# Graph layer, shared feed-forward network and top-1 routed experts, split fp32

A Trainium2 kernel in raw Bass, and a series of changes to it. Each change is traced through the code, then its result is given.

Pool, Act, DVE, PE and the DMA queues run separate instruction streams, ordered only by counting semaphores. Most fp32 operands are split into a high part (Act copies or loads) and a low part (DVE or Pool subtractions), and PE accumulates the products in eight PSUM banks. The first loop normalises 16 row tiles and projects them. Later quarters aggregate over the adjacency matrix, then run a gate and a shared feed-forward network in blocks whose `gel`, `gel_hi` and `gel_lo` buffers have two slots. Rows are then routed top-1, scattered to `sorted_x` and run through the experts, whose weights sit in the two slots of `ering`, laid over buffers of the earlier phases.

## The inputs

The reference program's inputs, by name, type and shape:

~~~text
x: float32 [2048, 256]
adj: float32 [2048, 2048]
L0_gnn_W: float32 [256, 256]
L0_gnn_b: float32 [256]
L0_ffn_gate_w: float32 [8, 256]
L0_ffn_w1: float32 [8, 1024, 256]
L0_ffn_w2: float32 [8, 256, 1024]
L0_ffn_w3: float32 [8, 1024, 256]
L0_ffn_sw1: float32 [1024, 256]
L0_ffn_sw2: float32 [256, 1024]
~~~

## The kernel

This version passes the check below. Parts that the changes do not touch are left out, as marked.

~~~python
from contextlib import ExitStack
import concourse.bass as bass
from concourse import mybir
F32 = mybir.dt.float32
F32R = mybir.dt.float32r
BF16 = mybir.dt.bfloat16
I32 = mybir.dt.int32
U32 = mybir.dt.uint32
ALU = mybir.AluOpType
ACT = mybir.ActivationFunctionType
AX_X = mybir.AxisListType.X
P = 128
BANK = 512
EPS = 1e-5
def gnn_moe(nc, x_in, adj_t, w_in, b_in, gate_t, experts, sw1_t, sw2_t, out):
    N, D = x_in.shape
    E = gate_t.shape[1]
    I = sw1_t.shape[1]
    NT = N // P
    KD = D // P
    NI = I // P
    QT = BANK // P
    NQ = NT // QT
    CJ = 2
    NC = NT // CJ
    RAW = 4
    TURN = NT - 4
    AR = 4
    HALF = 2 * P
    NB = 2 * NQ * NI
    STEPS = NT + E - 1
    WCOL = experts.shape[2]
    W2AT = 2 * KD * I
    EC = 12
    ECW = WCOL // EC
    ER = 4
    EP = [0, W2AT // 4, W2AT, WCOL]
    EUP = W2AT // ECW
    IH = I // BANK
    assert KD == 2 and IH == 2 and NT == NQ * QT and RAW % 2 == 0 and NC % RAW == 0
    ROW = D + 2
    sorted_x = nc.dram_tensor("sorted_x", (STEPS * P, ROW), F32, kind="Internal").ap()
    base = (nc.sbuf_base + 31) // 32 * 32
    top = [base]
    size = {F32: 4, F32R: 4, BF16: 2, I32: 4, U32: 4}
    def place(name, shape, dtype, at=None):
        n = size[dtype]
        for k in shape[1:]:
            n *= k
        n = (n + 31) // 32 * 32
        where = top if at is None else at
        t = nc.alloc_sbuf_tensor_at(name, shape, dtype, offset=where[0])
        where[0] += n
        assert where[0] <= nc.sbuf_usable_end, (name, where[0])
        return t
# ... lines 56 to 120 left out
    zero_at = [top[0]]
    eraw = place("eraw", [P, ER, ECW], F32)
    zeros = place("zeros", [P, ROW], F32, zero_at)
    front = [top[0]]
    ering = place("ering", [P, 2, 2, WCOL], F32R)
    zz = place("zz", [P, NT, 2, D], F32R, front)
    araw = place("araw", [P, RAW, CJ, BANK], F32, front)
    a_hi = place("a_hi", [P, AR, BANK], F32R, front)
    a_lo = place("a_lo", [P, AR, BANK], F32R, front)
    sw1_raw = place("sw1_raw", [P, KD, I], F32, front)
    sw2_raw = place("sw2_raw", [P, NI, D], F32, front)
    w_raw = place("w_raw", [P, KD, D], F32, front)
    w_hi = place("w_hi", [P, KD, D], F32R, front)
    w_lo = place("w_lo", [P, KD, D], F32R, front)
    bias = place("bias", [P, D], F32, front)
    agg_at = [front[0]]
    xnT_hi = place("xnT_hi", [P, 2, KD, P], F32R, front)
    xnT_lo = place("xnT_lo", [P, 2, KD, P], F32R, front)
    agg = place("agg", [P, QT, D], F32, agg_at)
    count = place("count", [P, 2, CJ, BANK], BF16, front)
    assert front[0] <= top[0], (front[0], top[0])
    LAST = (NQ - 2) * 2 * NI
    STD_AT, XF_AT, GATE_AT, RANKS_AT = 6, 10, 12, 15
    DVE_AT = 20
    with ExitStack() as ctx:
        bank = [ctx.enter_context(nc.psum_tensor(f"bank{i}", [P, BANK], F32)) for i in range(8)]
        def xf_bank(q, b):
            return bank[(0 if q == NQ - 1 else 4) + b]
        def logit_bank(q, b):
            return bank[(0 if q == NQ - 1 else 6) + b]
        def shared_bank(hq, k):
            return bank[(2 if hq > 2 * (NQ - 2) and hq % 2 else 6) + k]
        def sem(name):
            return ctx.enter_context(nc.semaphore(name))
# ... lines 155 to 160 left out
        pad_zeroed = sem("pad_zeroed")
        consts = sem("consts")
        pool_self = sem("pool_self")
        dve_consts = sem("dve_consts")
# ... lines 165 to 196 left out
        sh_lo = sem("sh_lo")
        sh_used = sem("sh_used")
        sh_free = sem("sh_free")
        hot_ok = sem("hot_ok")
        rank_ps = sem("rank_ps")
        routed = sem("routed")
        top1_ok = sem("top1_ok")
        exp_ok = sem("exp_ok")
        scattered = sem("scattered")
        ehi_loaded = [sem(f"ehi_loaded{h}") for h in range(3)]
        eraw_loaded = [sem(f"eraw_loaded{s}") for s in range(ER)]
        elo_ok = sem("elo_ok")
        xs_loaded = [sem(f"xs_loaded{s}") for s in range(2)]
        xsT_ps = sem("xsT_ps")
        xsT_hi_ok = sem("xsT_hi_ok")
        xsT_lo_ok = sem("xsT_lo_ok")
        up_ps = sem("up_ps")
        silu_ok = sem("silu_ok")
        hid_ok = sem("hid_ok")
        hidT_ps = sem("hidT_ps")
        hidT_hi_ok = sem("hidT_hi_ok")
        hidT_lo_ok = sem("hidT_lo_ok")
        steps_done = sem("steps_done")
        y_copied = sem("y_copied")
        y_ok = sem("y_ok")
# ... lines 222 to 225 left out
        def acc(it):
            return bank[it]
        def two_tiles(xfT, q, b):
            return xfT[:, q % 2, :, b * HALF:(b + 1) * HALF].rearrange("p k (t n) -> p t k n", t=2)
# ... lines 230 to 236 left out
            def chunk(q, c, n):
                if n is not None:
                    sp.wait_ge(adj_lo_ok, (n - RAW + 1) * CJ)
                    sp.wait_ge(adj_counted, (n - RAW + 1) * CJ)
                src = adj_t[c * CJ * P:(c + 1) * CJ * P, bass.ds(q * BANK, BANK)]
                sp.dma_start(araw[:, c % RAW, :, :], src.rearrange("(j p) i -> p j i", p=P)
                             ).then_inc(adj_loaded[c % RAW], 16)
# ... lines 244 to 257 left out
        def _(pool):
            selfs = [0]
            def then_wait(ins):
                selfs[0] += 1
                ins.then_inc(pool_self, 1)
                pool.wait_ge(pool_self, selfs[0])
            then_wait(pool.memset(ident[:], 0.0))
            pool.affine_select(out=ident[:], in_=ident[:], compare_op=ALU.not_equal, fill=1.0, base=0,
                               pattern=[[-1, P]], channel_multiplier=1).then_inc(consts, 1)
            then_wait(pool.memset(zeros[:], 0.0))
            pool.memset(zeros[:, D:D + 1], float(2 * NT * P)).then_inc(consts, 1)
            pool.iota(rows[:, :, D:D + 1], pattern=[[P, NT], [0, 1]], base=0, channel_multiplier=1,
                      allow_small_or_imprecise_dtypes=True).then_inc(consts, 1)
            then_wait(pool.memset(ones[:], 1.0))
            pool.affine_select(out=before[:], in_=ones[:], compare_op=ALU.is_gt, fill=0.0, base=0,
                               pattern=[[1, P]], channel_multiplier=-1).then_inc(consts, 1)
            then_wait(pool.memset(upto[:], 1.0))
            pool.affine_select(out=upto[:], in_=upto[:], compare_op=ALU.is_ge, fill=0.0, base=0,
                               pattern=[[1, E], [-1, E]], channel_multiplier=0).then_inc(consts, 1)
            pool.iota(e_less[:], pattern=[[0, NT], [1, E]], base=-E, channel_multiplier=0,
                      allow_small_or_imprecise_dtypes=True).then_inc(consts, 1)
            pool.iota(k128[:], pattern=[[0, E], [P, NT]], base=0, channel_multiplier=0,
                      allow_small_or_imprecise_dtypes=True).then_inc(consts, 1)
            pool.iota(s_iota[:], pattern=[[1, STEPS], [0, E]], base=0, channel_multiplier=0,
                      allow_small_or_imprecise_dtypes=True).then_inc(consts, 1)
            def adj_lows(q, first, last):
                for j in range(first, last):
                    adj_low(j % (RAW * CJ), q * NT + j)
            def adj_low(u, n):
                pool.wait_ge(adj_hi_ok, n + 1)
                pool.tensor_tensor(a_lo[:, u % AR, :], araw[:, u // CJ, u % CJ, :],
                                   a_hi[:, u % AR, :].bitcast(F32), ALU.subtract).then_inc(adj_lo_ok, 1)
            def first_lows():
                pool.wait_ge(bias_loaded, 16)
                for t in range(NT):
                    adj_low(t % (RAW * CJ), t)
                    pool.wait_ge(z_copied, t + 1)
                    pool.tensor_tensor(norm[:, t, :], norm[:, t, :], bias[:], ALU.add).then_inc(bias_added, 1)
            def shared_lows(first, n):
                def one(u, m):
                    pool.wait_ge(sh_hi, m + 1)
                    pool.tensor_tensor(gel_lo[:, u, :], gel[:, u, :], gel_hi[:, u, :].bitcast(F32),
                                       ALU.subtract).then_inc(sh_lo, 1)
                if n == 2:
                    for u in range(2):
                        one(u, first + u)
                else:
                    with pool.Fori(0, n // 2) as m:
                        for u in range(2):
                            one(u, m * 2 + (first + u))
            def expert_high(e, slot, h):
                src = experts[bass.ds(e, 1), :, :].rearrange("a p n -> (a p) n")
                pool.dma_start(ering[:, slot, 0, EP[h]:EP[h + 1]], src[:, EP[h]:EP[h + 1]]
                               ).then_inc(ehi_loaded[h], 16)
            def expert(e, slot, last=None):
                if last is not None:
                    pool.wait_ge(xsT_ps, last)
                expert_high(e, slot, 0)
                expert_high(e, slot, 1)
                for c in range(EC):
                    if c * ECW == EP[2] // 2:
                        if last is not None:
                            pool.wait_ge(steps_done, last)
                        expert_high(e, slot, 2)
                    if c * ECW in EP:
                        pool.wait_ge(ehi_loaded[EP.index(c * ECW)], e * 16 + 16)
                    pool.wait_ge(eraw_loaded[c % ER], (e * (EC // ER) + (c // ER + 1)) * 16)
                    pool.tensor_tensor(ering[:, slot, 1, c * ECW:(c + 1) * ECW], eraw[:, c % ER, :],
                                       ering[:, slot, 0, c * ECW:(c + 1) * ECW].bitcast(F32),
                                       ALU.subtract).then_inc(elo_ok, 1)
            first_lows()
            adj_lows(1, 0, AR)
            for q in range(1, NQ):
                adj_lows(q, AR, NT)
                shared_lows((q - 1) * 2 * NI, NI)
                if q < NQ - 1:
                    for j in range(AR):
                        adj_lows(q + 1, j, j + 1)
                        shared_lows((q - 1) * 2 * NI + NI + j * NI // AR, NI // AR)
            pool.wait_ge(agg_free, NT)
            for h in range(3):
                expert_high(0, 0, h)
            shared_lows(LAST + NI, DVE_AT - NI)
            pool.wait_ge(pad_zeroed, 16)
            pool.wait_ge(routed, 2)
            pool.wait_ge(top1_ok, 1)
            for t in range(NT):
                pool.indirect_dma_start(out=sorted_x, out_offset=bass.IndirectOffsetOnAxis(ap=pos[:, t:t + 1], axis=0),
                                        in_=rows[:, t, :], in_offset=None).then_inc(scattered, 16)
            pool.wait_ge(elo_ok, EC)
            expert(1, 1)
            with pool.Fori(1, E // 2) as pair:
                for u in range(2):
                    last = pool.value_load(end_i[0:1, bass.ds(pair * 2 + (u - 2), 1)], min_val=1, max_val=STEPS + 1)
                    expert(pair * 2 + u, u, last)
            pool.wait_ge(x2_stored, 16)
            pool.wait_ge(token_ok, 1)
            for s in range(STEPS):
                pool.wait_ge(y_ok, s + 1)
                pool.indirect_dma_start(out=out, out_offset=bass.IndirectOffsetOnAxis(ap=row_token[:, s:s + 1], axis=0),
                                        in_=y_rows[:, s, :], in_offset=None, bounds_check=NT * P - 1,
                                        oob_is_err=False, compute_op=ALU.add).then_inc(out_stored, 16)
            pool.wait_ge(out_stored, 16 * STEPS)
        @block.scalar
        def _(act):
# ... lines 363 to 368 left out
            def stds(k):
                act.wait_ge(var_ready, QT * (k + 1))
                act.activation(std[:], mv[:, :, 1], ACT.Sqrt, bias=eps[:, 0:1]).then_inc(std_ready, 1)
            def xn_high(t):
                act.wait_ge(xnT_ps, t + 1)
                if t >= 2:
                    act.wait_ge(z_ps, t - 1)
                act.activation(xnT_hi[:, t % 2], bank[4 + t % 2][:, 0:D].rearrange("p (k n) -> p k n", k=KD),
                               ACT.Copy).then_inc(xnT_hi_ok, 1)
            def z_high(t):
                act.wait_ge(z_ps, t + 1)
                act.activation(zz[:, t, 0, :], bank[6 + t % 2][:, 0:D], ACT.Copy).then_inc(z_hi_ok, 1)
                act.activation(norm[:, t, :], bank[6 + t % 2][:, 0:D], ACT.Copy).then_inc(z_copied, 1)
            def adj_high(u, loads, used):
                act.wait_ge(adj_loaded[u // CJ], loads * 16)
                if used is not None:
                    act.wait_ge(agg_tile, used)
                act.activation(a_hi[:, u % AR, :], araw[:, u // CJ, u % CJ, :], ACT.Copy).then_inc(adj_hi_ok, 1)
            act.wait_ge(dve_consts, 1)
            stds(0)
            act.wait_ge(consts, 1)
            act.activation(ident_r[:], ident[:], ACT.Copy).then_inc(split_hi, 1)
            act.wait_ge(w_loaded, 16)
            act.activation(w_hi[:], w_raw[:], ACT.Copy).then_inc(split_hi, 1)
            xn_high(0)
            act.wait_ge(consts, 2)
            act.dma_start(sorted_x.rearrange("(s p) d -> p s d", p=P),
                          zeros[:, :].rearrange("p (a d) -> p a d", a=1).to_broadcast([P, STEPS, ROW])
                          ).then_inc(pad_zeroed, 16)
            for t in range(NT):
                if t % QT == 2 and t // QT + 1 < NQ:
                    stds(t // QT + 1)
                if t + 1 < NT:
                    xn_high(t + 1)
                adj_high(t % (RAW * CJ), t // (RAW * CJ) + 1, t - AR + 1 if t >= AR else None)
                z_high(t)
            def adj_highs(q, first, last):
                for j in range(first, last):
                    n = q * NT + j
                    adj_high(n % (RAW * CJ), n // (RAW * CJ) + 1, n - AR + 1)
            def copy_sums(q):
                act.wait_ge(agg_sum, q + 1)
                for it in range(QT):
                    act.activation(agg[:, it, :], acc(it)[:, 0:D], ACT.Copy).then_inc(agg_copied, 1)
            def xfT_highs(q):
                for b in range(2):
                    act.wait_ge(xfT_ps, 2 * q + b + 1)
                    act.activation(two_tiles(xfT_hi, q, b),
                                   xf_bank(q, b)[:, :].rearrange("p (t k n) -> p t k n", t=2, k=KD),
                                   ACT.Copy).then_inc(xfT_hi_ok, 1)
            def shared_blocks(first, n):
                def one(u, m, early):
                    act.wait_ge(sh_ps, m + 1)
                    if not early:
                        act.wait_ge(sh_lo, m - 1)
                    act.activation(gel[:, u, :], bank[4 + u][:, 0:HALF], ACT.Gelu).then_inc(sh_gelu, 1)
                    act.wait_ge(sh_gelu, m + 1)
                    if not early:
                        act.wait_ge(sh_used, m - 1)
                    act.activation(gel_hi[:, u, :], gel[:, u, :], ACT.Copy).then_inc(sh_hi, 1)
                skip = 2 if first == 0 else 0
                for m in range(skip):
                    one(m, m, True)
                if n - skip == 2:
                    for u in range(2):
                        one(u, first + skip + u, False)
                else:
                    with act.Fori(0, (n - skip) // 2) as m:
                        for u in range(2):
                            one(u, m * 2 + (first + skip + u), False)
            def split_shared():
                act.wait_ge(gate_loaded, 16)
                act.wait_ge(dve_consts, 2)
                act.activation(gate_r[:, :, 0:E], gate_raw[:], ACT.Copy).then_inc(split_hi, 1)
                act.wait_ge(shared_loaded, 32)
                act.activation(sw1_hi[:], sw1_raw[:], ACT.Copy).then_inc(split_hi, 1)
                act.activation(sw2_r[:, :, 0, :], sw2_raw[:], ACT.Copy).then_inc(split_hi, 1)
            adj_highs(1, 0, AR)
            copy_sums(0)
            for q in range(1, NQ):
                if q == 1:
                    split_shared()
                adj_highs(q, AR, TURN)
                stds(NQ + q - 1)
                adj_highs(q, TURN, TURN + AR - 1)
                xfT_highs(q - 1)
                adj_highs(q, TURN + AR - 1, NT)
                copy_sums(q)
                if q < NQ - 1:
                    shared_blocks((q - 1) * 2 * NI, NI)
                    for j in range(AR):
                        adj_highs(q + 1, j, j + 1)
                        shared_blocks((q - 1) * 2 * NI + NI + j * NI // AR, NI // AR)
            shared_blocks(LAST, STD_AT)
            stds(2 * NQ - 1)
            shared_blocks(LAST + STD_AT, XF_AT - STD_AT)
            xfT_highs(NQ - 1)
            shared_blocks(LAST + XF_AT, 4 * NI - XF_AT)
            def load_rows(s, u, dep):
                if dep is not None:
                    act.wait_ge(xsT_ps, dep)
                act.dma_start(xs[:, u, :], sorted_x[bass.ds(s * P, P), 0:D]).then_inc(xs_loaded[u], 16)
            def rows_high(n):
                act.wait_ge(xsT_ps, n)
                act.activation(xsT_hi[:], bank[7][:, 0:D].rearrange("p (k n) -> p k n", k=KD), ACT.Copy
                               ).then_inc(xsT_hi_ok, 1)
            def silus(s):
                for h in range(IH):
                    act.wait_ge(up_ps, s * IH + (h + 1))
                    act.activation(sil[:, h * BANK:(h + 1) * BANK], bank[h][:, :], ACT.Silu).then_inc(silu_ok, 1)
            def y_copy(s):
                act.wait_ge(steps_done, s + 2)
                act.activation(y_rows[:, bass.ds(s, 1), :].rearrange("p a d -> p (a d)"), bank[6][:, 0:D],
                               ACT.Copy).then_inc(y_copied, 1)
            def hid_highs(s):
                for h in range(IH):
                    act.wait_ge(hidT_ps, s * IH + (h + 1))
                    act.activation(hidT_hi[:, h * 4:(h + 1) * 4, :],
                                   bank[4 + h][:, :].rearrange("p (k n) -> p k n", n=P), ACT.Copy
                                   ).then_inc(hidT_hi_ok, 1)
            def step(s, u):
                if not isinstance(s, int) or s + 2 < STEPS:
                    load_rows(s + 2, 1 - u, s + 1)
                silus(s)
                if not isinstance(s, int) or s + 1 < STEPS:
                    rows_high(s + 2)
                y_copy(s - 1)
                hid_highs(s)
# ... lines 497 to 503 left out
            act.wait_ge(meta_loaded, 16)
            act.activation(wt_e[:], meta[:, :, 1], ACT.Exp).then_inc(exp_ok, 1)
            silus(0)
            rows_high(2)
# ... lines 508 to 517 left out
        def _(dve):
            selfs = [0]
            def chained(ins):
                selfs[0] += 1
                ins.then_inc(dve_self, 1)
            def settle():
                dve.wait_ge(dve_self, selfs[0])
            dve.memset(eps[:], EPS).then_inc(dve_consts, 1)
            dve.memset(gate_r[:].bitcast(F32), 0.0).then_inc(dve_consts, 1)
            chained(dve.memset(scan[:], 0.0))
            def statistics(tiles_of, first, last):
                for i in range(first, last):
                    chained(dve.bn_stats(stats[:, i, :], resid[:, tiles_of[i], :]))
            def aggregates():
                settle()
                for i in range(QT):
                    dve.bn_aggr(mv[:, i, :], stats[:, i, :]).then_inc(var_ready, 1)
            def variances(tiles_of):
                statistics(tiles_of, 0, QT)
                aggregates()
            def normalize(k, tiles_of, first=0, last=QT):
                if first == 0:
                    dve.wait_ge(std_ready, k + 1)
                    chained(dve.reciprocal(rstd[:], std[:]))
                    settle()
                for i, t in list(enumerate(tiles_of))[first:last]:
                    dve.tensor_scalar(norm[:, t, :], resid[:, t, :], mv[:, i, 0:1], rstd[:, i:i + 1],
                                      ALU.subtract, ALU.mult).then_inc(ln_ready, 1)
            def group(q):
                return range(q * QT, (q + 1) * QT)
            def xn_low(t):
                dve.wait_ge(xnT_hi_ok, t + 1)
                dve.tensor_tensor(xnT_lo[:, t % 2], bank[4 + t % 2][:, 0:D].rearrange("p (k n) -> p k n", k=KD),
                                  xnT_hi[:, t % 2].bitcast(F32), ALU.subtract).then_inc(xnT_lo_ok, 1)
            def z_low(t):
                dve.wait_ge(z_hi_ok, t + 1)
                dve.wait_ge(z_copied, t + 1)
                dve.tensor_tensor(zz[:, t, 1, :], bank[6 + t % 2][:, 0:D], zz[:, t, 0, :].bitcast(F32),
                                  ALU.subtract).then_inc(z_ok, 1)
            def count_chunk(q, r, loads, n, first):
                dve.wait_ge(adj_loaded[r], loads * 16)
                into = count[:, q % 2, :, :]
                if first:
                    dve.tensor_scalar(into, araw[:, r, :, :], 0.0, None, ALU.not_equal).then_inc(adj_counted, CJ)
                else:
                    dve.wait_ge(adj_counted, n * CJ)
                    dve.scalar_tensor_tensor(into, araw[:, r, :, :], 0.0, into, ALU.not_equal, ALU.add
                                             ).then_inc(adj_counted, CJ)
# ... lines 566 to 569 left out
            dve.wait_ge(split_hi, 2)
            dve.tensor_tensor(w_lo[:], w_raw[:], w_hi[:].bitcast(F32), ALU.subtract).then_inc(split_lo, 1)
            xn_low(0)
            for t in range(NT):
# ... lines 574 to 576 left out
                if g < NQ and i == 0:
                    dve.wait_ge(x_loaded[g], 16)
                    dve.wait_ge(ln_ready, g * QT)
                if g < NQ and i < 2:
                    statistics(group(g), 2 * i, 2 * i + 2)
# ... lines 582 to 589 left out
            def split_shared():
                dve.wait_ge(split_hi, 3)
                dve.tensor_tensor(gate_r[:, :, E:2 * E], gate_raw[:], gate_r[:, :, 0:E].bitcast(F32),
                                  ALU.subtract).then_inc(split_lo, 1)
                dve.wait_ge(split_hi, 5)
                dve.tensor_tensor(sw1_lo[:], sw1_raw[:], sw1_hi[:].bitcast(F32), ALU.subtract
                                  ).then_inc(split_lo, 1)
                dve.tensor_tensor(sw2_r[:, :, 1, :], sw2_raw[:], sw2_r[:, :, 0, :].bitcast(F32),
                                  ALU.subtract).then_inc(split_lo, 1)
            def count_chunks(q, first, last):
                for c in range(first, last):
                    n = q * NC + c
                    count_chunk(q, c % RAW, n // RAW + 1, n, c == 0)
            def inverse_degree(q):
                dve.wait_ge(deg_ps, q + 1)
                chained(dve.tensor_scalar(deg[:], bank[5][:, 0:QT], 1.0, None, ALU.max))
                settle()
                dve.reciprocal(dinv2[:], deg[:]).then_inc(dinv_ok, 1)
# ... lines 608 to 623 left out
            def xfT_lows(q):
                for b in range(2):
                    dve.wait_ge(xfT_hi_ok, 2 * q + b + 1)
                    dve.tensor_tensor(two_tiles(xfT_lo, q, b),
                                      xf_bank(q, b)[:, :].rearrange("p (t k n) -> p t k n", t=2, k=KD),
                                      two_tiles(xfT_hi, q, b).bitcast(F32),
                                      ALU.subtract).then_inc(xfT_lo_ok, 1)
            def logits(q):
                def part(b, w):
                    return logit_bank(q, b)[:, :].rearrange("p (t n) -> p t n", t=2)[:, :, w * E:(w + 1) * E]
                dve.wait_ge(logit_ps, q + 1)
                for b in range(2):
                    chained(dve.tensor_copy(logit[:, q * QT + 2 * b:q * QT + 2 * b + 2, :], part(b, 1)))
                settle()
                for b in range(2):
                    at = logit[:, q * QT + 2 * b:q * QT + 2 * b + 2, :]
                    dve.tensor_tensor(at, part(b, 0), at, ALU.add).then_inc(logit_ok, 1)
            def add_shared(hq):
                dve.wait_ge(sh_used, (hq + 1) * NI)
                for k in range(2):
                    chained(dve.tensor_tensor(resid[:, hq * 2 + k, :], shared_bank(hq, k)[:, 0:D],
                                              resid[:, hq * 2 + k, :], ALU.add))
                settle()
                for k in range(2):
                    dve.tensor_tensor(resid[:, hq * 2 + k, :], shared_bank(hq, k)[:, D:2 * D],
                                      resid[:, hq * 2 + k, :], ALU.add).then_inc(sh_free, 1)
            inverse_degree(0)
            finish_gnn(0)
            for q in range(1, NQ):
                count_chunks(q, 0, RAW)
                if q > 1:
                    dve.wait_ge(ln_ready, NT + (q - 1) * QT)
                variances(group(q - 1))
                if q == 1:
# ... lines 658 to 662 left out
                logits(q - 1)
                finish_gnn(q)
                if q < NQ - 1:
                    add_shared(2 * (q - 1))
                    add_shared(2 * (q - 1) + 1)
            dve.wait_ge(ln_ready, NT + (NQ - 1) * QT)
            variances(group(NQ - 1))
            normalize(2 * NQ - 1, group(NQ - 1))
            xfT_lows(NQ - 1)
            add_shared(2 * (NQ - 2))
            logits(NQ - 1)
            dve.wait_ge(logit_ok, 2 * NQ)
            dve.wait_ge(consts, 8)
            def step(ins):
                chained(ins)
                settle()
            def over_e(ap):
                return ap.rearrange("p (t a) -> p t a", a=1).to_broadcast([P, NT, E])
            step(dve.tensor_reduce(top1[:], logit[:], AX_X, ALU.max))
            step(dve.tensor_tensor(hot[:], logit[:], over_e(top1[:]), ALU.is_equal))
            step(dve.tensor_tensor(r_a[:], hot[:], e_less[:], ALU.mult))
            step(dve.tensor_reduce(choice[:], r_a[:], AX_X, ALU.min))
            step(dve.tensor_tensor(hot[:], e_less[:], over_e(choice[:]), ALU.is_equal))
            dve.tensor_copy(hot_b[:], hot[:]).then_inc(hot_ok, 1)
            dve.tensor_tensor(rows[:, :, D + 1], top1[:], top1[:], ALU.subtract).then_inc(top1_ok, 1)
            dve.wait_ge(rank_ps, 1)
            ZT = NT // 2
            step(dve.tensor_copy(scan[:, 0, ZT:, :], bank[0][:, 0:NT * E].rearrange("p (t e) -> p t e", e=E)))
            step(dve.tensor_tensor(rank[:], bank[1][:, 0:NT * E].rearrange("p (t e) -> p t e", e=E),
                                   scan[:, 0, ZT:, :], ALU.subtract))
            a = 0
            for sh in (1, 2, 4, 8):
                step(dve.tensor_tensor(scan[:, 1 - a, ZT:, :], scan[:, a, ZT:, :],
                                       scan[:, a, ZT - sh:ZT - sh + NT, :], ALU.add))
                a = 1 - a
# ... lines 698 to 706 left out
            step(dve.tensor_tensor(r_a[:], scan[:, a, ZT:, :], rank[:], ALU.add))
            step(dve.tensor_scalar(ebase[:], ebase[:], float(P), None, ALU.mult))
            step(dve.tensor_tensor(r_a[:], r_a[:],
                                   ebase[:].rearrange("p (a e) -> p a e", a=1).to_broadcast([P, NT, E]), ALU.add))
# ... lines 711 to 713 left out
            step(dve.tensor_tensor(r_s[:], ends[:].rearrange("p (a e) -> p a e", a=1).to_broadcast([P, STEPS, E]),
                                   s_iota[:], ALU.is_le))
            step(dve.tensor_reduce(step_f[:], r_s[:], AX_X, ALU.add))
            step(dve.tensor_scalar(step_i[:], step_f[:], float(E - 1), None, ALU.min))
            step(dve.tensor_scalar(step_slot[:], step_i[:], 1, None, ALU.bitwise_and))
            step(dve.tensor_scalar(step_f[:], step_f[:], float(E - 1), float(EC), ALU.min, ALU.mult))
            step(dve.tensor_scalar(step_chunks[:], step_f[:], float(EUP), None, ALU.add))
            dve.tensor_scalar(end_i[:], ends[:], 1.0, None, ALU.add).then_inc(routed, 1)
            add_shared(2 * NQ - 3)
            dve.wait_ge(sh_used, LAST + DVE_AT)
            for m in range(LAST + DVE_AT, NB):
                if m == NB - NI + 2:
                    add_shared(2 * NQ - 2)
                dve.wait_ge(sh_hi, m + 1)
                dve.tensor_tensor(gel_lo[:, m % 2, :], gel[:, m % 2, :], gel_hi[:, m % 2, :].bitcast(F32),
                                  ALU.subtract).then_inc(sh_lo, 1)
                c = m - (LAST + DVE_AT)
                if c < EC:
                    if c * ECW in EP:
                        dve.wait_ge(ehi_loaded[EP.index(c * ECW)], 16)
                    dve.wait_ge(eraw_loaded[c % ER], (c // ER + 1) * 16)
                    dve.tensor_tensor(ering[:, 0, 1, c * ECW:(c + 1) * ECW], eraw[:, c % ER, :],
                                      ering[:, 0, 0, c * ECW:(c + 1) * ECW].bitcast(F32),
                                      ALU.subtract).then_inc(elo_ok, 1)
            add_shared(2 * NQ - 1)
            def rows_low(n):
                dve.wait_ge(xsT_hi_ok, n)
                dve.tensor_tensor(xsT_lo[:], bank[7][:, 0:D].rearrange("p (k n) -> p k n", k=KD),
                                  xsT_hi[:].bitcast(F32), ALU.subtract).then_inc(xsT_lo_ok, 1)
            def hids(s):
                for h in range(IH):
                    dve.wait_ge(silu_ok, s * IH + (h + 1))
                    dve.scalar_tensor_tensor(hid[:, h * BANK:(h + 1) * BANK], bank[2 + h][:, :],
                                             row_wt[:, bass.ds(s, 1)],
                                             sil[:, h * BANK:(h + 1) * BANK], ALU.mult, ALU.mult
                                             ).then_inc(hid_ok, 1)
            def hid_lows(s):
                for h in range(IH):
                    dve.wait_ge(hidT_hi_ok, s * IH + (h + 1))
                    dve.tensor_tensor(hidT_lo[:, h * 4:(h + 1) * 4, :],
                                      bank[4 + h][:, :].rearrange("p (k n) -> p k n", n=P),
                                      hidT_hi[:, h * 4:(h + 1) * 4, :].bitcast(F32), ALU.subtract
                                      ).then_inc(hidT_lo_ok, 1)
            def y_add(s):
                dve.wait_ge(y_copied, s + 1)
                y = y_rows[:, bass.ds(s, 1), :].rearrange("p a d -> p (a d)")
                dve.tensor_tensor(y, bank[6][:, D:2 * D], y, ALU.add).then_inc(y_ok, 1)
# ... lines 761 to 769 left out
            def one_step(s, more):
                hids(s)
                if more:
                    rows_low(s + 2)
                y_add(s - 1)
                hid_lows(s)
# ... lines 776 to 782 left out
        def _(pe):
            def transposes(into, source):
                for k in range(KD):
                    ins = pe.transpose(into[:, k * P:(k + 1) * P], source[:, k * P:(k + 1) * P], ident[:])
                return ins
            def xn_transpose(t):
                pe.wait_ge(ln_ready, t + 1)
                if t >= 2:
                    pe.wait_ge(xnT_lo_ok, t - 1)
                transposes(bank[4 + t % 2], norm[:, t, :]).then_inc(xnT_ps, 1)
            def z_tile(t):
# ... lines 794 to 803 left out
                ins.then_inc(z_ps, 1)
            def agg_part(j, s, n, first=False):
                pe.wait_ge(adj_lo_ok, n + 1)
                zt = zz[:, bass.ds(j, 1), :, :].rearrange("p a h d -> p (a h d)")
                for it in range(QT):
                    if first and not (isinstance(n, int) and n == 0):
                        pe.wait_ge(agg_free, n // NT * QT - QT + it + 1)
                    pe.matmul(acc(it)[:, :], a_hi[:, s, it * P:(it + 1) * P], zt,
                              start=first, stop=False)
                    ins = pe.matmul(acc(it)[:, 0:D], a_lo[:, s, it * P:(it + 1) * P], zt[:, 0:D],
                                    start=False, stop=False)
                ins.then_inc(agg_tile, 1)
            def agg_end(q):
                for it in range(QT):
                    ins = pe.matmul(acc(it)[:, :], ident_r[:], zz[:, q * QT + it, :, :].rearrange("p h d -> p (h d)"),
                                    start=False, stop=True)
                ins.then_inc(agg_sum, 1)
                pe.wait_ge(adj_counted, (q + 1) * NT)
                for it in range(QT):
                    for j in range(CJ):
                        ins = pe.matmul(bank[5][:, it:it + 1], count[:, q % 2, j, it * P:(it + 1) * P],
                                        ones[:, 0:1], start=j == 0, stop=j == CJ - 1)
                ins.then_inc(deg_ps, 1)
            pe.wait_ge(consts, 4)
            xn_transpose(0)
            pe.wait_ge(split_lo, 1)
            for t in range(NT):
                if t + 1 < NT:
                    xn_transpose(t + 1)
                z_tile(t)
                if t >= 2:
                    pe.wait_ge(z_ok, t - 1)
                    agg_part(t - 2, (t - 2) % AR, t - 2, t == 2)
            for t in range(NT - 2, NT):
                pe.wait_ge(z_ok, t + 1)
                agg_part(t, t % AR, t)
            pe.wait_ge(z_copied, NT)
            agg_end(0)
            def agg_quarter(q):
                for u in range(AR):
                    agg_part(u, u, q * NT + u, u == 0)
                with pe.Fori(1, TURN // AR) as c:
                    for u in range(AR):
                        agg_part(c * AR + u, u, c * AR + (q * NT + u))
                xf_transposes(q - 1)
                for j in range(TURN, NT):
                    agg_part(j, j % AR, q * NT + j)
                pe.wait_ge(xfT_lo_ok, 2 * q)
                agg_end(q)
            def xf_transposes(q):
                if q == NQ - 1:
                    pe.wait_ge(agg_free, NT)
                elif q > 0:
                    pe.wait_ge(sh_gelu, 2 * q * NI)
                for it in range(QT):
                    t = q * QT + it
                    pe.wait_ge(ln_ready, NT + t + 1)
                    ins = transposes(xf_bank(q, it // 2)[:, (it % 2) * D:(it % 2 + 1) * D], norm[:, t, :])
                    if it % 2:
                        ins.then_inc(xfT_ps, 1)
            def gate(q):
                if 0 < q < NQ - 1:
                    pe.wait_ge(sh_free, 2 * q * 2)
                for it in range(QT):
                    pe.wait_ge(xfT_lo_ok, 2 * q + (2 if q == NQ - 1 else it // 2 + 1))
                    n = 0
                    for k in range(KD):
# ... lines 871 to 889 left out
            def shared_down(m):
# ... lines 891 to 901 left out
                for k in range(2):
                    pe.matmul(shared_bank(hq, k)[:, :], gel_hi[:, m % 2, k * P:(k + 1) * P],
                              sw2_r[:, ib, :, :].rearrange("p h d -> p (h d)"), start=ib == 0, stop=False)
                    ins = pe.matmul(shared_bank(hq, k)[:, 0:D], gel_lo[:, m % 2, k * P:(k + 1) * P],
                                    sw2_r[:, ib, 0, :], start=False, stop=ib == NI - 1)
                ins.then_inc(sh_used, 1)
            def shared(first, n, between={}):
                for m in range(first, first + n + 2):
                    if m - first in between:
                        between[m - first]()
                    if m < first + n:
                        shared_up(m)
                    if m >= first + 2:
                        shared_down(m - 2)
            def ranks():
                pe.wait_ge(hot_ok, 1)
                flat = hot_b[:].rearrange("p t e -> p (t e)")
                pe.matmul(bank[0][:, 0:NT * E], ones[:], flat, start=True, stop=True)
                pe.matmul(bank[1][:, 0:NT * E], before[:], flat, start=True, stop=True).then_inc(rank_ps, 1)
            for q in range(1, NQ):
                agg_quarter(q)
                pe.wait_ge(split_lo, 4)
                gate(q - 1)
                pe.wait_ge(dinv_ok, q + 1)
# ... lines 926 to 929 left out
            def rows_transpose(u, loads):
                pe.wait_ge(xs_loaded[u], loads * 16)
                transposes(bank[7], xs[:, u, :]).then_inc(xsT_ps, 1)
# ... lines 933 to 951 left out
            def hid_transposes(s):
                for h in range(IH):
                    pe.wait_ge(hid_ok, s * IH + (h + 1))
                    for k in range(NI // IH):
                        ins = pe.transpose(bank[4 + h][:, k * P:(k + 1) * P],
                                           hid[:, h * BANK + k * P:h * BANK + (k + 1) * P], ident[:])
                    ins.then_inc(hidT_ps, 1)
            def down(s):
# ... lines 960 to 964 left out
                for k in range(NI):
                    if k % (NI // IH) == 0:
                        pe.wait_ge(hidT_lo_ok, s * IH + (k // (NI // IH) + 1))
                    w2 = ering[:, bass.ds(slot, 1), :, W2AT + k * D:W2AT + (k + 1) * D].rearrange("p a h n -> p (a h) n")
                    pe.matmul(bank[6][:, :], hidT_hi[:, k, :], w2, start=k == 0, stop=False)
                    ins = pe.matmul(bank[6][:, 0:D], hidT_lo[:, k, :],
                                    ering[:, bass.ds(slot, 1), 0, W2AT + k * D:W2AT + (k + 1) * D].rearrange(
                                        "p a n -> p (a n)"),
                                    start=False, stop=k == NI - 1)
                ins.then_inc(steps_done, 1)
            pe.wait_ge(sh_free, 2 * 2 * NQ)
            pe.transpose(bank[7][:, 0:P], ident[:], ident[:]).then_inc(steps_done, 1)
            rows_transpose(0, 1)
            up(0)
            rows_transpose(1, 1)
            hid_transposes(0)
            def one_step(s, u, loads):
                up(s)
                if loads is not None:
                    rows_transpose(u, loads)
                else:
                    pe.transpose(bank[7][:, 0:P], ident[:], ident[:]).then_inc(xsT_ps, 1)
                down(s - 1)
                hid_transposes(s)
# ... lines 989 to 996 left out
def kernel(x, adj, L0_gnn_W, L0_gnn_b, L0_ffn_gate_w, L0_ffn_w1, L0_ffn_w2, L0_ffn_w3, L0_ffn_sw1, L0_ffn_sw2):
# ... lines 998 to 1000 left out
    def by_rows(w):
        e, r, n = w.shape
        return w.reshape(e, r // P, P, n).transpose(0, 2, 1, 3).reshape(e, P, -1)
# ... lines 1004 to 1018 left out
    args = [nc.dram_tensor(k, v.shape, mybir.dt.from_np(v.dtype), kind="ExternalInput").ap()
            for k, v in arrays.items()]
    out = nc.dram_tensor("out", np.asarray(x).shape, F32, kind="ExternalOutput").ap()
# ... lines 1022 to 1025 left out
~~~

## The check

Each version is built for the chip and then run in the instruction-level simulator with its race detector on. The run must end, and the outputs must be finite and agree with the reference within bounds. A version can fail by a data race (a PSUM bank conflict among them), a semaphore race, a deadlock, NaN or inf, wrong values, a read of memory that it has not written, or a refusal by the build. The simulator fills memory that was never written with NaN and refuses most reads of bytes that still belong to an earlier tile.

## Change 1, to the kernel above

~~~diff
--- before.py
+++ after.py
@@ -391,15 +391,15 @@
             act.wait_ge(w_loaded, 16)
             act.activation(w_hi[:], w_raw[:], ACT.Copy).then_inc(split_hi, 1)
             xn_high(0)
-            act.wait_ge(consts, 2)
+            act.wait_ge(consts, 3)
             act.dma_start(sorted_x.rearrange("(s p) d -> p s d", p=P),
                           zeros[:, :].rearrange("p (a d) -> p a d", a=1).to_broadcast([P, STEPS, ROW])
                           ).then_inc(pad_zeroed, 16)
             for t in range(NT):
+                if t + 1 < NT:
+                    xn_high(t + 1)
                 if t % QT == 2 and t // QT + 1 < NQ:
                     stds(t // QT + 1)
-                if t + 1 < NT:
-                    xn_high(t + 1)
                 adj_high(t % (RAW * CJ), t // (RAW * CJ) + 1, t - AR + 1 if t >= AR else None)
                 z_high(t)
             def adj_highs(q, first, last):
~~~

The change raises Act's `consts` wait before the `sorted_x` padding store from 2 to 3, and moves `xn_high(t + 1)` ahead of `stds(t // QT + 1)` in Act's first loop. Two things are to be checked: whether `xn_high(t + 1)` can finish without the `std_ready` increment that now follows it, and whether `consts` at 3 is reachable there and covers both writes of `zeros`.

`stds(t // QT + 1)` runs only at t = 4m + 2 and raises `std_ready` to m + 2. `xn_high(t + 1)` waits for `z_ps` at 4m + 2, a count that `z_high(t - 1)` already waited for one trip earlier, and for `xnT_ps` at 4m + 4. The latter comes from `xn_transpose(t + 1)`, which needs `xnT_lo_ok` at 4m + 2, supplied by `xn_low(t - 1)` after an `xn_high` two trips back, and `ln_ready` at 4m + 4. Those are the tiles of groups 0 to m, and `normalize` of group m waits for `std_ready` at m + 1, raised by the previous `stds`. The increment now behind is not needed.

Pool raises `consts` for `ident`, for column D of `zeros`, then for the `rows` iota, waiting only on its own `pool_self`. The whole-tile memset finishes through `then_wait` before the column write. The Trainium skill's GPSIMD Engine Reference has each core finish its share before the next instruction, and completion needs all eight, so 3 covers both writes and is reached.

Verdict: it passes the check.

Result: the version passed the check.

## Change 2, to the kernel above

~~~diff
--- before.py
+++ after.py
@@ -140,7 +140,7 @@
     count = place("count", [P, 2, CJ, BANK], BF16, front)
     assert front[0] <= top[0], (front[0], top[0])
     LAST = (NQ - 2) * 2 * NI
-    STD_AT, XF_AT, GATE_AT, RANKS_AT = 6, 10, 12, 15
+    STD_AT, XF_AT, GATE_AT, RANKS_AT = 6, 10, 12, 14
     DVE_AT = 20
     with ExitStack() as ctx:
         bank = [ctx.enter_context(nc.psum_tensor(f"bank{i}", [P, BANK], F32)) for i in range(8)]
@@ -203,6 +203,7 @@
         top1_ok = sem("top1_ok")
         exp_ok = sem("exp_ok")
         scattered = sem("scattered")
+        ehi_first = [sem(f"ehi_first{h}") for h in range(3)]
         ehi_loaded = [sem(f"ehi_loaded{h}") for h in range(3)]
         eraw_loaded = [sem(f"eraw_loaded{s}") for s in range(ER)]
         elo_ok = sem("elo_ok")
@@ -294,6 +295,8 @@
                     pool.wait_ge(z_copied, t + 1)
                     pool.tensor_tensor(norm[:, t, :], norm[:, t, :], bias[:], ALU.add).then_inc(bias_added, 1)
             def shared_lows(first, n):
+                if n == 0:
+                    return
                 def one(u, m):
                     pool.wait_ge(sh_hi, m + 1)
                     pool.tensor_tensor(gel_lo[:, u, :], gel[:, u, :], gel_hi[:, u, :].bitcast(F32),
@@ -305,22 +308,21 @@
                     with pool.Fori(0, n // 2) as m:
                         for u in range(2):
                             one(u, m * 2 + (first + u))
-            def expert_high(e, slot, h):
+            def expert_high(e, slot, h, loaded=ehi_loaded):
                 src = experts[bass.ds(e, 1), :, :].rearrange("a p n -> (a p) n")
                 pool.dma_start(ering[:, slot, 0, EP[h]:EP[h + 1]], src[:, EP[h]:EP[h + 1]]
-                               ).then_inc(ehi_loaded[h], 16)
+                               ).then_inc(loaded[h], 16)
             def expert(e, slot, last=None):
                 if last is not None:
                     pool.wait_ge(xsT_ps, last)
-                expert_high(e, slot, 0)
-                expert_high(e, slot, 1)
+                    expert_high(e, slot, 0)
+                    expert_high(e, slot, 1)
                 for c in range(EC):
-                    if c * ECW == EP[2] // 2:
-                        if last is not None:
-                            pool.wait_ge(steps_done, last)
+                    if c * ECW == EP[2] // 2 and last is not None:
+                        pool.wait_ge(steps_done, last)
                         expert_high(e, slot, 2)
                     if c * ECW in EP:
-                        pool.wait_ge(ehi_loaded[EP.index(c * ECW)], e * 16 + 16)
+                        pool.wait_ge(ehi_loaded[EP.index(c * ECW)], e * 16)
                     pool.wait_ge(eraw_loaded[c % ER], (e * (EC // ER) + (c // ER + 1)) * 16)
                     pool.tensor_tensor(ering[:, slot, 1, c * ECW:(c + 1) * ECW], eraw[:, c % ER, :],
                                        ering[:, slot, 0, c * ECW:(c + 1) * ECW].bitcast(F32),
@@ -329,15 +331,22 @@
             adj_lows(1, 0, AR)
             for q in range(1, NQ):
                 adj_lows(q, AR, NT)
-                shared_lows((q - 1) * 2 * NI, NI)
                 if q < NQ - 1:
+                    shared_lows((q - 1) * 2 * NI, NI)
                     for j in range(AR):
                         adj_lows(q + 1, j, j + 1)
                         shared_lows((q - 1) * 2 * NI + NI + j * NI // AR, NI // AR)
+            shared_lows(LAST, 2)
             pool.wait_ge(agg_free, NT)
             for h in range(3):
-                expert_high(0, 0, h)
-            shared_lows(LAST + NI, DVE_AT - NI)
+                expert_high(0, 0, h, ehi_first)
+                shared_lows(LAST + 2 + 2 * h, 2)
+            shared_lows(LAST + 8, XF_AT - 6)
+            pool.wait_ge(ln_ready, 2 * NT)
+            for h in range(3):
+                expert_high(1, 1, h)
+                shared_lows(LAST + XF_AT + 2 + 2 * h, 2)
+            shared_lows(LAST + XF_AT + 8, DVE_AT - XF_AT - 8)
             pool.wait_ge(pad_zeroed, 16)
             pool.wait_ge(routed, 2)
             pool.wait_ge(top1_ok, 1)
@@ -385,6 +394,8 @@
                     act.wait_ge(agg_tile, used)
                 act.activation(a_hi[:, u % AR, :], araw[:, u // CJ, u % CJ, :], ACT.Copy).then_inc(adj_hi_ok, 1)
             act.wait_ge(dve_consts, 1)
+            act.activation(wt_e[:, 0:1], eps[:], ACT.Sqrt).then_inc(act_self, 1)
+            act.wait_ge(act_self, 1)
             stds(0)
             act.wait_ge(consts, 1)
             act.activation(ident_r[:], ident[:], ACT.Copy).then_inc(split_hi, 1)
@@ -669,7 +680,6 @@
             variances(group(NQ - 1))
             normalize(2 * NQ - 1, group(NQ - 1))
             xfT_lows(NQ - 1)
-            add_shared(2 * (NQ - 2))
             logits(NQ - 1)
             dve.wait_ge(logit_ok, 2 * NQ)
             dve.wait_ge(consts, 8)
@@ -685,6 +695,7 @@
             step(dve.tensor_tensor(hot[:], e_less[:], over_e(choice[:]), ALU.is_equal))
             dve.tensor_copy(hot_b[:], hot[:]).then_inc(hot_ok, 1)
             dve.tensor_tensor(rows[:, :, D + 1], top1[:], top1[:], ALU.subtract).then_inc(top1_ok, 1)
+            add_shared(2 * (NQ - 2))
             dve.wait_ge(rank_ps, 1)
             ZT = NT // 2
             step(dve.tensor_copy(scan[:, 0, ZT:, :], bank[0][:, 0:NT * E].rearrange("p (t e) -> p t e", e=E)))
~~~

The change loads expert 0 under new `ehi_first` semaphores, prefetches expert 1 earlier, reorders shared and routing work, and adds an early Sqrt. Two things are to be checked: whether the DVE loop's `ehi_loaded` wait orders its reads of `ering[:, 0, 0]` after expert 0's loads, and whether `ln_ready` at `2 * NT` puts expert 1's loads after the last use of the buffers under `ering[:, 1]`.

Pool issues three `expert_high(0, 0, h, ehi_first)` loads, then three `expert_high(1, 1, h)` loads, which raise `ehi_loaded[h]` to 16. DVE's wait is thus met by expert 1's piece. Both use Pool's software-generated descriptors. The Trainium skill (DMA: Bandwidth & Descriptors) states that there all 16 engines post a +1, each landing only after every earlier write of that engine. So 16 also proves that expert 0's earlier piece has landed.

Expert 1's loads fill `ering[:, 1, 0]`, 24,576 bytes over `a_hi`, `a_lo` and `sw1_raw`, 8,192 each. PE waits for `split_lo` at 4, past both uses of `sw1_raw`, and reads `a_hi` and `a_lo` last before raising `agg_sum` to `NQ`. `copy_sums(NQ - 1)` waits for that before `stds(2 * NQ - 1)`, which `normalize(2 * NQ - 1, ...)` needs for the last four of `2 * NT` increments.

Pool parks there after 12 lows from `LAST`; Act's `stds` follows only 6 blocks, so no circle forms. The lows total 2 + 6 + 4 + 6 + 2 = `DVE_AT`.

Verdict: it passes the check.

Result: the version passed the check.

## Change 3, on top of change 2

~~~diff
--- before.py
+++ after.py
@@ -440,13 +440,9 @@
                 skip = 2 if first == 0 else 0
                 for m in range(skip):
                     one(m, m, True)
-                if n - skip == 2:
+                with act.Fori(0, (n - skip) // 2) as m:
                     for u in range(2):
-                        one(u, first + skip + u, False)
-                else:
-                    with act.Fori(0, (n - skip) // 2) as m:
-                        for u in range(2):
-                            one(u, m * 2 + (first + skip + u), False)
+                        one(u, m * 2 + (first + skip + u), False)
             def split_shared():
                 act.wait_ge(gate_loaded, 16)
                 act.wait_ge(dve_consts, 2)
@@ -467,9 +463,8 @@
                 copy_sums(q)
                 if q < NQ - 1:
                     shared_blocks((q - 1) * 2 * NI, NI)
-                    for j in range(AR):
-                        adj_highs(q + 1, j, j + 1)
-                        shared_blocks((q - 1) * 2 * NI + NI + j * NI // AR, NI // AR)
+                    adj_highs(q + 1, 0, AR)
+                    shared_blocks((q - 1) * 2 * NI + NI, NI)
             shared_blocks(LAST, STD_AT)
             stds(2 * NQ - 1)
             shared_blocks(LAST + STD_AT, XF_AT - STD_AT)
@@ -741,7 +736,7 @@
                 c = m - (LAST + DVE_AT)
                 if c < EC:
                     if c * ECW in EP:
-                        dve.wait_ge(ehi_loaded[EP.index(c * ECW)], 16)
+                        dve.wait_ge(ehi_first[EP.index(c * ECW)], 16)
                     dve.wait_ge(eraw_loaded[c % ER], (c // ER + 1) * 16)
                     dve.tensor_tensor(ering[:, 0, 1, c * ECW:(c + 1) * ECW], eraw[:, c % ER, :],
                                       ering[:, 0, 0, c * ECW:(c + 1) * ECW].bitcast(F32),
~~~

The change makes `shared_blocks` always loop with `act.Fori`, issues `adj_highs(q + 1, 0, AR)` before one merged `shared_blocks` call, and moves a DVE wait to `ehi_first`. Two things are to be checked: whether those `adj_highs` need nothing that the later shared blocks must first release, and whether `ehi_first` at 16 orders each DVE read of `ering[:, 0, 0]` after its load.

`adj_highs(q + 1, 0, AR)` fills the four `a_hi` slots and waits for `agg_tile` at no more than `(q + 1) * NT`. `copy_sums(q)` has already waited for `agg_sum` at q + 1, which PE raises after every `agg_part` of quarter q. The copies also need chunks 0 and 1, whose loads wait for `adj_lo_ok` and `adj_counted` at no more than 16(q + 1) - 4. Pool issues those lows in `adj_lows(q, AR, NT)`, ahead of the group's shared lows, and `agg_end(q)` waits for the full quarter's `adj_counted`. None of these waits depends on the merged blocks. Pool still alternates one adjacency low with two shared lows, and finds `adj_hi_ok` raised.

The loop makes 3 trips after the two early blocks, 4 for each other call of 8 blocks, then 3, 2 and 11 from `LAST`, so each block runs once with slot `u` equal to its parity.

`ehi_first[h]` gets its 16 from one load, of columns `EP[h]:EP[h + 1]` of `ering[:, 0, 0]`. DVE waits for it at chunks 0, 2 and 8, the first chunk of each piece. Every read follows its load.

Verdict: it passes the check.

Result: the version passed the check.

## Change 4, to the kernel above

~~~diff
--- before.py
+++ after.py
@@ -720,7 +720,6 @@
             step(dve.tensor_scalar(step_chunks[:], step_f[:], float(EUP), None, ALU.add))
             dve.tensor_scalar(end_i[:], ends[:], 1.0, None, ALU.add).then_inc(routed, 1)
             add_shared(2 * NQ - 3)
-            dve.wait_ge(sh_used, LAST + DVE_AT)
             for m in range(LAST + DVE_AT, NB):
                 if m == NB - NI + 2:
                     add_shared(2 * NQ - 2)
@@ -825,8 +824,8 @@
                                         ones[:, 0:1], start=j == 0, stop=j == CJ - 1)
                 ins.then_inc(deg_ps, 1)
             pe.wait_ge(consts, 4)
+            pe.wait_ge(split_lo, 1)
             xn_transpose(0)
-            pe.wait_ge(split_lo, 1)
             for t in range(NT):
                 if t + 1 < NT:
                     xn_transpose(t + 1)
~~~

The change drops DVE's `sh_used` wait before its final `gel_lo` loop and moves PE's first `split_lo` wait ahead of `xn_transpose(0)`. Two things are to be checked: whether Pool's last `sh_lo` increment and `gel_lo` write are still ordered before the DVE loop's first, and whether `split_lo` can reach 1 without anything that `xn_transpose(0)` produces.

Pool's last `shared_lows` call ends with block `LAST + 19`, in slot 1, and DVE's loop begins with block `LAST + 20`, in slot 0. DVE's first subtraction waits only for `sh_hi` at `LAST + 21`. Act raises that after waiting for `sh_lo` and `sh_used` at `m - 1`, which is `LAST + 19`: this covers Pool's blocks up to `LAST + 18` and not its last one. `add_shared(2 * NQ - 3)` asks for `sh_used` at `LAST + 16` only.

So DVE may increment `sh_lo` while Pool is still subtracting block `LAST + 19`. The count then reaches `LAST + 20` without that block. PE's `shared_down` for it reads `gel_lo` slot 1, and Act's `act.wait_ge(sh_lo, m - 1)` for block `LAST + 21` guards the overwrite of `gel` slot 1; both depend on this count, which either engine can supply. That is a semaphore race.

`split_lo` reaches 1 with `w_lo`, which waits for `split_hi` at 2. Act's `w_hi` stands before `xn_high(0)` and DVE's `w_lo` before `xn_low(0)`, so that wait needs no transpose and holds.

Verdict: it fails with a semaphore race.

Result: the version failed with a semaphore race.

~~~text
SemaphoreRace: DVE (I-2351) increments semaphore 148:sh_lo from 52 to 53 and is not ordered after PE (I-4212)'s wait for it >= 52, which can be met by Pool (I-715) (incremented it to 52) and also by this update: on hardware the wait may pass after either.
~~~

## Change 5, on top of change 2

~~~diff
--- before.py
+++ after.py
@@ -394,23 +394,21 @@
                     act.wait_ge(agg_tile, used)
                 act.activation(a_hi[:, u % AR, :], araw[:, u // CJ, u % CJ, :], ACT.Copy).then_inc(adj_hi_ok, 1)
             act.wait_ge(dve_consts, 1)
-            act.activation(wt_e[:, 0:1], eps[:], ACT.Sqrt).then_inc(act_self, 1)
-            act.wait_ge(act_self, 1)
             stds(0)
             act.wait_ge(consts, 1)
             act.activation(ident_r[:], ident[:], ACT.Copy).then_inc(split_hi, 1)
             act.wait_ge(w_loaded, 16)
             act.activation(w_hi[:], w_raw[:], ACT.Copy).then_inc(split_hi, 1)
             xn_high(0)
-            act.wait_ge(consts, 2)
+            act.wait_ge(consts, 3)
             act.dma_start(sorted_x.rearrange("(s p) d -> p s d", p=P),
                           zeros[:, :].rearrange("p (a d) -> p a d", a=1).to_broadcast([P, STEPS, ROW])
                           ).then_inc(pad_zeroed, 16)
             for t in range(NT):
+                if t + 1 < NT:
+                    xn_high(t + 1)
                 if t % QT == 2 and t // QT + 1 < NQ:
                     stds(t // QT + 1)
-                if t + 1 < NT:
-                    xn_high(t + 1)
                 adj_high(t % (RAW * CJ), t // (RAW * CJ) + 1, t - AR + 1 if t >= AR else None)
                 z_high(t)
             def adj_highs(q, first, last):
@@ -741,7 +739,7 @@
                 c = m - (LAST + DVE_AT)
                 if c < EC:
                     if c * ECW in EP:
-                        dve.wait_ge(ehi_loaded[EP.index(c * ECW)], 16)
+                        dve.wait_ge(ehi_first[EP.index(c * ECW)], 16)
                     dve.wait_ge(eraw_loaded[c % ER], (c // ER + 1) * 16)
                     dve.tensor_tensor(ering[:, 0, 1, c * ECW:(c + 1) * ECW], eraw[:, c % ER, :],
                                       ering[:, 0, 0, c * ECW:(c + 1) * ECW].bitcast(F32),
~~~

The change removes Act's early Sqrt, raises a `consts` wait to 3, puts `xn_high(t + 1)` before `stds(t // QT + 1)`, and makes the DVE loop wait on `ehi_first`. Two things are to be checked: whether `xn_high(t + 1)` never depends on the `std_ready` increment now behind it, and whether `ehi_first` at 16 orders each DVE read of `ering[:, 0, 0]` after its load.

At t = 4m + 2 the `stds` call supplies `std_ready` number m + 2, for group m + 1. Tile t + 1 = 4m + 3 is the last of group m. Its `xn_transpose` needs `ln_ready` at 4m + 4, all from groups 0 to m, whose `normalize` asks for `std_ready` no higher than m + 1. It also needs `xnT_lo_ok` at 4m + 2, from `xn_low(4m + 1)`, whose `xn_high` ran two trips before. The `z_ps` count in `xn_high(t + 1)` is the one `z_high(t - 1)` has passed. No wait reaches the increment behind it.

`consts` at 3 adds Pool's `rows` iota to the `ident` and `zeros` increments; Pool waits only on `pool_self` there. The removed Sqrt wrote one column of `wt_e`, which the later Exp writes in full.

`expert_high(0, 0, h, ehi_first)` is one load that adds 16 to `ehi_first[h]`, so 16 means the whole piece has landed. `EP` is [0, 1024, 4096, 6144] and `ECW` is 512: DVE waits at chunks 0, 2 and 8, where each piece begins. All 12 reads follow their loads.

Verdict: it passes the check.

Result: the version passed the check.
